# A change to a kernel

A Trainium2 kernel in raw Bass. Each change is traced through the code before it is run; then its result is given, and at the end why.

## The inputs

From the reference program:

~~~python
kernel_name = 'mk_conv_seq_d2_conv_nchw512_d00502'
_drawn_inputs = setup_inputs
def setup_inputs(seed: int = 0):
    np.random.seed(seed)
    _w = jnp.asarray
    def _rec_inputs():
        import jax
        import jax.numpy as jnp
        _gk = jax.random.key(seed)
        x = -9.26e-05 + 0.9999 * jax.random.normal(jax.random.fold_in(_gk, 1), (8, 512, 96, 96), jnp.float32)
        return x
    x = _rec_inputs()
    def _L0_conv_setup():
        import jax, jax.numpy as jnp
        import numpy as np
        N, C, H, W = (8, 512, 96, 96)
        CQK = C // 8
        NEG = -1e+30
        key = jax.random.key(seed)
        ks = jax.random.split(key, 8)
        s = 0.02
        return {'x': jax.random.normal(ks[0], (N, C, H, W), dtype=jnp.float32), 'wq': jax.random.normal(ks[1], (CQK, C), dtype=jnp.float32) * s, 'bq': jax.random.normal(ks[2], (CQK,), dtype=jnp.float32) * s, 'wk': jax.random.normal(ks[3], (CQK, C), dtype=jnp.float32) * s, 'bk': jax.random.normal(ks[4], (CQK,), dtype=jnp.float32) * s, 'wv': jax.random.normal(ks[5], (C, C), dtype=jnp.float32) * s, 'bv': jax.random.normal(ks[6], (C,), dtype=jnp.float32) * s, 'gamma': jnp.float32(0.5)}
    _L0_conv_all = _L0_conv_setup()
    _L0_conv_in = {k: v for k, v in _L0_conv_all.items() if k in ('wq', 'bq', 'wk', 'bk', 'wv', 'bv', 'gamma', )}
    del _L0_conv_all
    def _L1_conv_setup():
        import jax, jax.numpy as jnp
        import numpy as np
        import jax.scipy.linalg as jsl
        EPS = 0.001
        GROUP_SIZE = 16
        key = jax.random.key(seed)
        x = jax.random.normal(key, (32, 512, 56, 56), dtype=jnp.float32)
        return {'x': x}
    _L1_conv_all = _L1_conv_setup()
    _L1_conv_in = {k: v for k, v in _L1_conv_all.items() if k in ()}
    del _L1_conv_all
    return {
        "x": x,
        "L0_conv_wq": _L0_conv_in["wq"],
        "L0_conv_bq": _L0_conv_in["bq"],
        "L0_conv_wk": _L0_conv_in["wk"],
        "L0_conv_bk": _L0_conv_in["bk"],
        "L0_conv_wv": _L0_conv_in["wv"],
        "L0_conv_bv": _L0_conv_in["bv"],
        "L0_conv_gamma": _L0_conv_in["gamma"],
    }
def setup_inputs(seed=0):
    import zlib
    import numpy as np
    out = dict(_drawn_inputs(seed))
    spreads = {}
    factors = {'L0_conv_bq': 8.0, 'L0_conv_bk': 8.0, 'L0_conv_bv': 8.0}
    for name, (base, spread) in spreads.items():
        noise = np.random.default_rng([zlib.crc32(name.encode()), seed]).standard_normal(out[name].shape)
        drawn = base * np.exp(spread * noise) if base else spread * noise
        out[name] = jnp.asarray(drawn.astype(out[name].dtype))
    for name, factor in factors.items():
        out[name] = (out[name] * factor).astype(out[name].dtype)
    return out
~~~

## The kernel

This version passes the check below. Parts that the changes do not touch are left out, as marked.

~~~python
from contextlib import ExitStack
import numpy as np
import concourse.bass as bass
from concourse import mybir
def criss_cross_whitening_kernel(nc, x, wq_t, bq, wk_t, bk, wv_t, bv, gamma, out):
    F32 = mybir.dt.float32
    F16 = mybir.dt.float16
    F32R = mybir.dt.float32r
    ALU = mybir.AluOpType
    ACT = mybir.ActivationFunctionType
    AX = mybir.AxisListType
    ds = bass.ds
    N, C, H, W = x.shape
    P = 128
    HW = H * W
    D = wq_t.shape[1]
    KC = C // P
    TP = 256
    NT = HW // TP
    SUB = TP // P
    TQ = 512
    NQ = HW // TQ
    QS = 6
    R = 8
    NG = H // R
    LS = 128
    RT = 4
    NTR = 2 * H // RT
    TB = 512
    NB = HW // TB
    SB = TB // P
    GS, EPS = 16, 0.001
    GROUPS = C // GS
    BPC = P // GS
    GC = 2 * P + 2
    HALF_TOP = 2.0 ** 15
    ATT_UP = 2.0 ** 14
    assert NQ % QS == 0 and NB % 3 == 0 and NG % 3 == 0
    assert H == W and NT % 6 == 0 and NB % 2 == 0 and NG % 4 == 0 and H % R == 0 and KC % 2 == 0
    PAIR_V = 2 * NG
    PAIR_A = PAIR_V + NT
    PAIR_USES = PAIR_A + KC * 2 * NG
    READY_A = 2 * NG
    PAIR_READY = READY_A + KC * 2 * NG
    BANK_G = NTR
    BANK_USES = BANK_G + KC * NB
    UNITS = SUB * NT
    D_STAT = 8
    D_FAC = 10
    D_TURN = 12
    TPT = NTR // (NT - D_TURN)
    SUMS = 2 * NG // D_STAT
    ACC_LOADS = 2 * NG // 4
    Y_PIECE = 3 * TB
    Y_STORES = 2 * HW // Y_PIECE
    BIASED = NT + KC - 2
    SMALL = 6
    CHAIN0 = 3
    BOUNDS = 9
    assert TPT == 2 and SUMS * D_STAT == 2 * NG
    x_px = x.rearrange("n (k p) h w -> n p k (h w)", p=P)
    out_px = out.rearrange("n (k p) h w -> n k p (h w)", p=P)
    v_dram = nc.dram_tensor("v_dram", [N, KC, HW, 2, P], F16)
    y_dram = nc.dram_tensor("y_dram", [N, KC, P, HW], F32)
# ... lines 65 to 67 left out
    gram_dram = nc.dram_tensor("gram_dram", [C, GC], F32)
    wmat_dram = nc.dram_tensor("wmat_dram", [GROUPS, GS, GS], F32)
    wbias_dram = nc.dram_tensor("wbias_dram", [GROUPS, GS], F32)
    ctx = ExitStack()
    with ctx:
        def sb(name, shape):
            return ctx.enter_context(nc.sbuf_tensor(name, shape, F32))
        def sem(name):
            return ctx.enter_context(nc.semaphore(name))
        qk = sb("qk", [P, 2, HW])
        att = sb("att", [P, 2, HW])
        wqk = sb("wqk", [P, KC, 2 * D])
        wv_hi = ctx.enter_context(nc.sbuf_tensor("wv_hi", [P, KC, C], F32R))
        wv_lo = ctx.enter_context(nc.sbuf_tensor("wv_lo", [P, KC, C], F32R))
        xt = sb("xt", [P, 2, KC, TP])
        xs = ctx.enter_context(nc.sbuf_tensor("xs", [P, 2, 2, KC, P], F32R))
        vbuf = ctx.enter_context(nc.sbuf_tensor("vbuf", [P, 2 * R * 2 * P], F16))
        ytr = ctx.enter_context(nc.sbuf_tensor("ytr", [P, 2, SB, GC], F16))
# ... lines 86 to 92 left out
        off_diag = sb("off_diag", [H, H])
        stat = sb("stat", [P, 10, H])
        gram_sb = sb("gram_sb", [P, KC, GC])
        cst = sb("cst", [P, 24])
        vout = vbuf[:, :].rearrange("p (u k s h c) -> p u k s h c", u=2, k=KC, s=SUB, h=2)
        xs_halves = xs[:, :, :, :, :].bitcast(F16).rearrange("p u h k c -> p u (h k c)")
        vin = [xs_halves[:, u, :].rearrange("p (r c) -> p r c", r=R) for u in range(2)]
        vin += [vbuf[:, u * R * 2 * P:(u + 1) * R * 2 * P].rearrange("p (r c) -> p r c", r=R) for u in range(2)]
        xq = att[:, :, :].rearrange("p o i -> p (o i)")[:, 0:QS * KC * TQ].rearrange("p (u k t) -> p u k t", u=QS, k=KC)
        wv_raw = qk[:, 0, 0:KC * C].rearrange("p (k c) -> p k c", k=KC)
        wv_gam = qk[:, 1, 0:KC * C].rearrange("p (k c) -> p k c", k=KC)
        wv_abs = qk[:, 0, KC * C:2 * KC * C].rearrange("p (k c) -> p k c", k=KC)
        ones_sq = qk[:, 1, KC * C:KC * C + P]
        bv_rep = qk[:, 1, KC * C + P:KC * C + P + C]
        q_lines = qk[0:D, 0, :].rearrange("p (y x) -> p y x", x=W)
        k_lines = qk[0:D, 1, :].rearrange("p (y x) -> p y x", x=W)
        q_ori = [q_lines, q_lines.rearrange("p y x -> p x y")]
        k_ori = [k_lines, k_lines.rearrange("p y x -> p x y")]
        att_lines = att[0:H, :, :].rearrange("p o (l i) -> p (o l) i", i=H)
        att_parts = att[0:H, :, :].bitcast(F16).rearrange("p o (l h i) -> p (o l) h i", h=2, i=H)
        att4 = att[0:H, :, :].rearrange("p o (l i) -> p o l i", i=H)
        acc4 = qk[:, :, :].rearrange("p u (y x) -> p u y x", x=W)
        max_r, sum_r, max_c, sum_c, joint, fac_ct, fac_r, fac_c = (stat[0:H, i, :] for i in range(8))
        factor = stat[0:H, 6:8, :].rearrange("p o l -> p (o l)")
        shifted = stat[0:H, 8:10, :]
        bias_qk, gam = cst[:, 0:1], cst[:, 1:2]
        w_norm, bv_top = cst[:, 2:3], cst[:, 3:4]
        out_bias = cst[:, 8:12]
        v_up, v_down, y_up, y_down, y_down2, x_top, v_top, y_top, x_col = (cst[:, i:i + 1] for i in range(12, 21))
        pair = ctx.enter_context(nc.psum_tensor("pair", [P, 2, 2, 512], F32))
        bank = ctx.enter_context(nc.psum_tensor("bank", [P, 2, 512], F32))
        gram_ps = ctx.enter_context(nc.psum_tensor("gram_ps", [P, 512], F32))
        stat_ps = ctx.enter_context(nc.psum_tensor("stat_ps", [P, 512], F32))
        agg_ps = [pair[:, 0, :, :], pair[:, 1, :, :], bank[:, :, :]]
        turn_ps = [bank[:, 0, :], bank[:, 1, :], stat_ps[:, :]]
        def lines(u, parts):
            return pair[0:parts, u, :, :].rearrange("p b (r i) -> p (b r) i", i=LS)[:, :, 0:H]
        def agg_lines(v):
            return agg_ps[v].rearrange("p b (r i) -> p (b r) i", i=LS)[:, :, 0:H]
        consts_loaded = sem("consts_loaded")
# ... lines 133 to 142 left out
        pair_free = sem("pair_free")
        qk_ready = sem("qk_ready")
        qk_free = sem("qk_free")
        bank_ready = sem("bank_ready")
        bank_high = sem("bank_high")
        bank_free = sem("bank_free")
        v_high = sem("v_high")
# ... lines 150 to 154 left out
        bounds_done = sem("bounds_done")
        biased = sem("biased")
# ... lines 157 to 159 left out
        exp_done = sem("exp_done")
        masked = sem("masked")
        sums_done = sem("sums_done")
        stat_t = sem("stat_t")
        shift_done = sem("shift_done")
        shift_exp = sem("shift_exp")
# ... lines 166 to 169 left out
        y_stored = [sem(f"y_stored{u}") for u in range(2)]
# ... lines 171 to 184 left out
        FT = 2304
        FN = HW // FT
        FB = 384
        HFB = FT // FB // 2
# ... lines 189 to 217 left out
                def load_x(t, u):
                    sp.dma_start(xt[:, u, :, :], x_px[n, :, :, ds(t * TP, TP)]).then_inc(x_loaded[u], 16)
# ... lines 220 to 281 left out
        def _(pool):
            pool.memset(ident[:, :], 1.0).then_inc(consts_made, 1)
            pool.memset(gram_sb[:, :, :], 0.0).then_inc(consts_made, 1)
            pool.memset(ones_sq, 1.0).then_inc(consts_made, 1)
            pool.memset(ones_row[:, :], 1.0).then_inc(consts_made, 1)
            pool.memset(off_diag[:, :], 1.0).then_inc(consts_made, 1)
            pool.wait_ge(consts_made, 5)
            pool.affine_select(out=ident[:, :], in_=ident[:, :], compare_op=ALU.is_equal, fill=0.0, base=0,
                               pattern=[[-1, P]], channel_multiplier=1).then_inc(consts_made, 1)
            pool.affine_select(out=off_diag[:, :], in_=off_diag[:, :], compare_op=ALU.not_equal, fill=0.0, base=0,
                               pattern=[[-1, H]], channel_multiplier=1).then_inc(consts_made, 1)
            pool.wait_ge(consts_made, 7)
            with pool.Fori(0, N) as n:
                def low_part(t, u, q):
                    pool.wait_ge(xs_hi, n * UNITS + t * SUB + (q + 1))
                    pool.tensor_tensor(xs[:, q, 1, :, :], xt[:, u, :, q::SUB], xs[:, q, 0, :, :].bitcast(F32),
                                       ALU.subtract).then_inc(xs_lo, 1)
                def stage(i, v):
                    pool.wait_ge(factors, n * 2 + 2)
                    pool.wait_ge(bank_ready, n * BANK_USES + i * TPT + (v + 1))
                    l = i * (TPT * RT) + v * RT
                    pool.tensor_tensor(pstage[:, v, :, :], att_lines[:, ds(l, RT), :],
                                       factor[:, ds(l, RT)].unsqueeze(2).broadcast_to([H, RT, H]),
                                       ALU.mult).then_inc(staged, 1)
                for q in range(SUB):
                    low_part(0, 0, q)
                with pool.Fori(0, NG) as g:
                    pool.wait_ge(exp_done, n * 2 * NG + g + (NG + 1))
                    cols = att4[:, 1, ds(g * R, R), :]
                    pool.tensor_tensor(cols, cols, off_diag[:, :].unsqueeze(1).broadcast_to([H, R, H]), ALU.mult).then_inc(masked, 1)
                with pool.Fori(0, D_TURN // 2) as j:
                    for u in (1, 0):
                        for q in range(SUB):
                            low_part(j * 2 + (2 - u), u, q)
                with pool.Fori(0, (NT - D_TURN) // 2 - 1) as j:
                    for u in range(2):
                        for v in range(TPT):
                            stage(j * 2 + u, v)
                        for q in range(SUB):
                            low_part(j * 2 + (D_TURN + u + 1), 1 - u, q)
                for v in range(TPT):
                    stage(NT - 2 - D_TURN, v)
                for q in range(SUB):
                    low_part(NT - 1, 1, q)
                for v in range(TPT):
                    stage(NT - 1 - D_TURN, v)
        @block.scalar
        def _(act):
            act.sem_inc(qk_free, 2)
            act.sem_inc(biased, 2)
            for u in range(2):
                act.sem_inc(v_stored[u], 16)
                act.sem_inc(y_stored[u], 16)
                act.sem_inc(out_stored[u], 16)
            act.sem_inc(fin_free[0], 2)
            act.wait_ge(weights_scaled, 1)
            nc.scalar.copy(wv_hi[:, :, :], wv_gam).then_inc(weights_hi, 1)
            nc.scalar.activation(wv_abs, wv_gam, ACT.Abs).then_inc(weights_abs, 1)
            with act.Fori(0, N) as n:
                def high_part(t, u, q, load):
                    act.wait_ge(x_loaded[u], n * (NT * 8) + load * 16)
                    act.wait_ge(unit_read, n * UNITS + t * SUB + (q + 3))
                    nc.scalar.copy(xs[:, q, 0, :, :], xt[:, u, :, q::SUB]).then_inc(xs_hi, 1)
                def split_next(t, u):
                    for q in range(SUB):
                        high_part(t + 1, 1 - u, q, load_of(t + 1, 1 - u))
                def load_of(t, u):
                    return t // 2 + 1
                def values_high(t, u, store):
                    act.wait_ge(unit_read, n * UNITS + t * SUB + (SUB + 4))
                    act.wait_ge(v_stored[u], n * (8 * NT) + store * 16 + 16)
                    nc.scalar.activation(vout[:, u, :, :, 0, :].rearrange("p k s c -> p s k c"),
                                         pair[:, u, :, :].rearrange("p s (k c) -> p s k c", c=P),
                                         ACT.Identity, scale=v_up).then_inc(v_high, 1)
                def store_v(t, u):
                    act.wait_ge(pair_free, n * PAIR_USES + t + (PAIR_V + 3))
                    act.dma_start(v_tile[n, ds(t * P, P), :, :],
                                  vout[:, u, :, :, :, :].rearrange("p k s h c -> p k (s h c)")).then_inc(v_stored[u], 16)
                def turned_high(i, v):
                    act.wait_ge(bank_ready, n * BANK_USES + i * TPT + (v + 3))
                    nc.scalar.activation(att_parts[:, ds(i * (TPT * RT) + v * RT, RT), 0, :],
                                         bank[0:H, v, 0:RT * H].rearrange("p (r i) -> p r i", i=H),
                                         ACT.Copy, scale=ATT_UP).then_inc(bank_high, 1)
                def residual(t, u):
                    for cc in range(2):
                        last = nc.scalar.activation(qk[:, cc, ds(t * TP, TP)], xt[:, u, cc, :], ACT.Identity,
                                                    bias=out_bias[:, cc:cc + 1])
                    last.then_inc(biased, 1)
                act.wait_ge(y_stored[0], n * (Y_STORES * 16) + 16)
                act.wait_ge(y_stored[1], n * (Y_STORES * 16) + 16)
                with act.Fori(0, NQ // 2) as j:
                    for u in range(2):
                        t = j * 2 + u
                        act.wait_ge(qk_ready, n * NQ + t + 1)
                        nc.scalar.activation(qk[0:D, 0, ds(t * TQ, TQ)], bank[0:D, u, :], ACT.Identity, bias=cst[0:D, 0:1])
                        nc.scalar.activation(qk[0:D, 1, ds(t * TQ, TQ)], bank[D:2 * D, u, :], ACT.Identity,
                                             bias=cst[D:2 * D, 0:1]).then_inc(qk_free, 1)
                for q in range(SUB):
                    high_part(0, 0, q, 1)
                with act.Fori(0, 2 * NG) as g:
                    act.wait_ge(pair_free, n * PAIR_USES + g + 3)
                    flat = att[0:H, :, :].rearrange("p o i -> p (o i)")[:, ds(g * R * H, R * H)]
                    nc.scalar.activation(flat, flat, ACT.Exp).then_inc(exp_done, 1)
                residual(0, 0)
                split_next(0, 0)
                values_high(0, 0, 0)
                with act.Fori(0, D_STAT // 2 - 1) as j:
                    for u in (1, 0):
                        t = j * 2 + (2 - u)
                        residual(t, u)
# ... lines 392 to 395 left out
                for t in range(D_STAT - 1, D_TURN):
                    if t == D_STAT:
                        act.wait_ge(shift_done, n * 2 + 2)
                        nc.scalar.activation(shifted, shifted, ACT.Exp).then_inc(shift_exp, 1)
                    residual(t, t % 2)
                    split_next(t, t % 2)
                    values_high(t, t % 2, t // 2)
# ... lines 403 to 462 left out
        def _(dve):
# ... lines 464 to 468 left out
            def link(ins):
                steps[0] += 1
                ins.then_inc(chain, 1)
                dve.wait_ge(chain, steps[0])
            dve.wait_ge(consts_loaded, 8 * 16)
            nc.vector.tensor_scalar(wv_gam, wv_raw, gam, None, ALU.mult).then_inc(weights_scaled, 1)
            nc.vector.memset(ytr[:, :, :, 2 * P:GC], 1.0)
            nc.vector.tensor_scalar(out_bias, out_bias, gam, None, ALU.mult)
            link(nc.vector.tensor_scalar(bv_rep, bv_rep, gam, None, ALU.mult))
            link(nc.vector.tensor_reduce(bv_top, bv_rep, AX.X, ALU.max, apply_absolute_value=True))
            dve.wait_ge(weights_hi, 1)
            nc.vector.tensor_tensor(wv_lo[:, :, :], wv_gam, wv_hi[:, :, :].bitcast(F32), ALU.subtract).then_inc(weights_lo, 1)
            dve.wait_ge(norm_ready, 1)
            link(nc.vector.tensor_reduce(w_norm, stat_ps[:, 0:C], AX.X, ALU.max))
            dve.wait_ge(consts_made, 7)
            with dve.Fori(0, N) as n:
                def values_low(t, u):
                    dve.wait_ge(v_high, n * NT + t + 1)
                    for q in range(SUB):
                        last = nc.vector.scalar_tensor_tensor(
                            vout[:, u, :, q, 1, :], pair[:, u, q, :].rearrange("p (k c) -> p k c", c=P), v_up,
                            vout[:, u, :, q, 0, :], ALU.mult, ALU.subtract)
                    last.then_inc(pair_free, 1)
                def turned_low(i, v):
                    dve.wait_ge(bank_high, n * BANK_USES + i * TPT + (v + 1))
                    l = i * (TPT * RT) + v * RT
                    nc.vector.scalar_tensor_tensor(
                        att_parts[:, ds(l, RT), 1, :], bank[0:H, v, 0:RT * H].rearrange("p (r i) -> p r i", i=H), ATT_UP,
                        att_parts[:, ds(l, RT), 0, :], ALU.mult, ALU.subtract).then_inc(bank_free, 1)
                def small(k, ins, base):
                    ins.then_inc(chain, 1)
                    dve.wait_ge(chain, n * (SMALL + BOUNDS) + (CHAIN0 + base + k))
                with dve.Fori(0, NQ // QS) as j:
                    for u in range(QS):
                        dve.wait_ge(xq_loaded[u], n * (NQ // QS * 16) + j * 16 + 16)
                        nc.vector.tensor_reduce(xmax[:, ds(j * QS + u, 1)], xq[:, u, :, :], AX.XY, ALU.max,
                                                apply_absolute_value=True).then_inc(x_seen, 1)
                dve.wait_ge(x_seen, n * NQ + NQ)
                nc.vector.tensor_reduce(x_col, xmax[:, :], AX.X, ALU.max).then_inc(bound_m, 1)
                dve.wait_ge(bound_t, n * 2 + 1)
                nc.vector.tensor_reduce(x_top[0:1, :], stat_ps[0:1, 0:P], AX.X, ALU.max).then_inc(bound_m, 1)
                dve.wait_ge(bound_t, n * 2 + 2)
                small(1, nc.vector.tensor_copy(x_top, stat_ps[:, P:P + 1]), 0)
                small(2, nc.vector.tensor_scalar(v_top, x_top, w_norm, 1e-20, ALU.mult, ALU.max), 0)
                small(3, nc.vector.tensor_scalar(y_top, x_top, v_top, bv_top, ALU.add, ALU.add), 0)
                small(4, nc.vector.reciprocal(v_up, v_top), 0)
                small(5, nc.vector.reciprocal(y_up, y_top), 0)
                small(6, nc.vector.tensor_scalar(v_up, v_up, HALF_TOP, None, ALU.mult), 0)
                small(7, nc.vector.tensor_scalar(y_up, y_up, HALF_TOP, None, ALU.mult), 0)
                small(8, nc.vector.tensor_scalar(y_down, y_top, 1.0 / HALF_TOP, None, ALU.mult), 0)
                small(9, nc.vector.tensor_scalar(v_down, v_top, 1.0 / (HALF_TOP * ATT_UP), None, ALU.mult), 0)
                nc.vector.tensor_tensor(y_down2, y_down, y_down, ALU.mult).then_inc(bounds_done, 1)
                for o in range(2):
                    mx = max_r if o == 0 else max_c
                    with dve.Fori(0, NG // 2) as g:
                        for u in range(2):
                            l = (g * 2 + u) * R
                            dve.wait_ge(pair_ready, n * PAIR_READY + g * 2 + (o * NG + u + 1))
                            nc.vector.tensor_reduce(mx[:, ds(l, R)], lines(u, H), AX.X, ALU.max).then_inc(group_max, 1)
                            dve.wait_ge(group_max, n * 2 * NG + g * 2 + (o * NG + u + 1))
                            nc.vector.tensor_tensor(att4[:, o, ds(l, R), :], lines(u, H),
                                                    mx[:, ds(l, R)].unsqueeze(2).broadcast_to([H, R, H]),
                                                    ALU.subtract).then_inc(pair_free, 1)
                for o in range(2):
                    with dve.Fori(0, D_STAT // 4) as j:
                        for u in range(2):
                            for e in range(SUMS):
                                g = j * (2 * SUMS) + (u * SUMS + e)
                                if o == 0:
                                    dve.wait_ge(exp_done, n * 2 * NG + g + 1)
                                else:
                                    dve.wait_ge(masked, n * NG + g + 1)
                                nc.vector.tensor_reduce((sum_r, sum_c)[o][:, ds(g * R, R)], att4[:, o, ds(g * R, R), :],
                                                        AX.X, ALU.add).then_inc(sums_done, 1)
                            values_low(j * 2 + (o * D_STAT // 2 + u), u)
                dve.wait_ge(stat_t, n * 2 + 1)
                max_ct, sum_ct, fac_ps = (stat_ps[0:H, i * H:(i + 1) * H] for i in range(3))
                small(1, nc.vector.tensor_tensor(joint, max_r, max_ct, ALU.max), BOUNDS)
                nc.vector.tensor_tensor(shifted[:, 0, :], max_r, joint, ALU.subtract).then_inc(shift_done, 1)
                nc.vector.tensor_tensor(shifted[:, 1, :], max_ct, joint, ALU.subtract).then_inc(shift_done, 1)
                dve.wait_ge(shift_exp, n + 1)
                nc.vector.tensor_tensor(fac_r, sum_r, shifted[:, 0, :], ALU.mult).then_inc(chain, 1)
                small(3, nc.vector.tensor_tensor(fac_ct, sum_ct, shifted[:, 1, :], ALU.mult), BOUNDS)
                small(4, nc.vector.tensor_tensor(joint, fac_r, fac_ct, ALU.add), BOUNDS)
                small(5, nc.vector.reciprocal(joint, joint), BOUNDS)
                nc.vector.tensor_tensor(fac_ct, shifted[:, 1, :], joint, ALU.mult).then_inc(chain, 1)
                nc.vector.tensor_tensor(fac_r, shifted[:, 0, :], joint, ALU.mult).then_inc(factors, 1)
                for t in range(D_STAT, D_FAC):
# ... lines 557 to 566 left out
                nc.vector.memset(ytr_slots[2][:, :, 2 * P:GC], 1.0)
                for cc in range(KC):
                    cu = cc % 2
                    ready = 2 + NT + max(cc - 1, 0)
                    for o in range(2):
                        with dve.Fori(0, NG // 3) as g:
                            if o == 0:
                                dve.wait_ge(biased, n * BIASED + ready)
                            else:
                                dve.wait_ge(pair_free, n * PAIR_USES + (PAIR_A + 2 + (2 * cc + 1) * NG))
                            for u in range(3):
                                dve.wait_ge(pair_ready, n * PAIR_READY + g * 3 + (READY_A + (2 * cc + o) * NG + u + 1))
                                l = (g * 3 + u) * R
                                dst = acc4[:, cu, ds(l, R), :] if o == 0 else acc4[:, cu, :, ds(l, R)].rearrange("p y r -> p r y")
                                nc.vector.scalar_tensor_tensor(dst, agg_lines(u), v_down, dst, ALU.mult, ALU.add).then_inc(pair_free, 1)
                    with dve.Fori(0, NB // 3) as j:
                        for u in range(3):
# ... lines 584 to 592 left out
            INV = 1.0 / (N * HW)
# ... lines 594 to 636 left out
        def _(pe):
# ... lines 638 to 643 left out
            pe.wait_ge(weights_abs, 1)
            for k in range(KC):
                last = nc.tensor.matmul(stat_ps[:, 0:C], ones_sq, wv_abs[:, k, :], start=k == 0, stop=k == KC - 1)
            last.then_inc(norm_ready, 1)
            with pe.Fori(0, N) as n:
                def project_v(t, u):
                    pe.wait_ge(pair_free, n * PAIR_USES + t + (PAIR_V + 1))
                    for q in range(SUB):
                        pe.wait_ge(xs_lo, n * UNITS + t * SUB + (q + 1))
                        terms = [(xs[:, q, a, k, :], w[:, k, :]) for k in range(KC)
                                 for a, w in ((1, wv_hi), (0, wv_lo), (0, wv_hi))]
                        for i, (lhs, rhs) in enumerate(terms):
                            last = nc.tensor.matmul(pair[:, u, q, :], lhs, rhs, start=i == 0, stop=i == len(terms) - 1)
                        last.then_inc(unit_read, 1)
                with pe.Fori(0, NQ // QS) as j:
                    for u in range(QS):
                        pe.wait_ge(xq_loaded[u], n * (NQ // QS * 16) + j * 16 + 16)
                        pe.wait_ge(bank_free, n * BANK_USES + 2)
                        pe.wait_ge(qk_free, n * NQ + j * QS + (u + 1))
                        for k in range(KC):
                            last = nc.tensor.matmul(bank[:, u % 2, :], wqk[:, k, :], xq[:, u, k, :], start=k == 0, stop=k == KC - 1)
                        last.then_inc(qk_ready, 1)
                pe.wait_ge(bound_m, n * 2 + 1)
                nc.tensor.transpose(stat_ps[0:1, 0:P], x_col, ident[:, :]).then_inc(bound_t, 1)
                pe.wait_ge(bound_m, n * 2 + 2)
                nc.tensor.matmul(stat_ps[:, P:P + 1], ones_row[:, :], x_top[0:1, :], start=True, stop=True).then_inc(bound_t, 1)
                for e in range(2 * NG):
                    o, g = divmod(e, NG)
                    if e == 0:
                        pe.wait_ge(qk_free, n * NQ + (NQ + 2))
                    pe.wait_ge(pair_free, n * PAIR_USES + (e + 1))
                    for r in range(R):
                        last = nc.tensor.matmul(lines(e % 2, H)[:, r, :], q_ori[o][:, g * R + r, :],
                                                k_ori[o][:, g * R + r, :], start=True, stop=True)
                    last.then_inc(pair_ready, 1)
                with pe.Fori(0, D_STAT // 2) as j:
                    for u in range(2):
                        project_v(j * 2 + u, u)
                pe.wait_ge(sums_done, n * 2 * NG + 2 * NG)
                nc.tensor.transpose(stat_ps[0:H, 0:H], max_c, ident[0:H, 0:H])
                nc.tensor.transpose(stat_ps[0:H, H:2 * H], sum_c, ident[0:H, 0:H]).then_inc(stat_t, 1)
                for t in range(D_STAT, D_FAC):
                    project_v(t, t % 2)
                pe.wait_ge(chain, n * (SMALL + BOUNDS) + (CHAIN0 + BOUNDS + 6))
                nc.tensor.transpose(stat_ps[0:H, 2 * H:3 * H], fac_ct, ident[0:H, 0:H]).then_inc(stat_t, 1)
                for t in range(D_FAC, D_TURN):
                    project_v(t, t % 2)
# ... lines 691 to 718 left out
                        def turn(b):
                            if b == 0:
                                pe.wait_ge(pair_free, n * PAIR_USES + cp * (4 * NG) + (PAIR_A + 2 + (cu + 1) * 2 * NG))
                            pe.wait_ge(bank_free, n * BANK_USES + cp * (2 * NB) + (BANK_G + cu * NB + max(b, 2)))
                            for s in range(SB):
                                last = nc.tensor.transpose(turn_ps[b % 3][:, s * P:(s + 1) * P],
                                                           qk[:, cu, (b * SB + s) * P:(b * SB + s + 1) * P], ident[:, :])
                            last.then_inc(bank_ready, 1)
                        def products(b):
                            if b == 0:
                                pe.wait_ge(gram_added, n * KC + cp * 2 + (cu + 1))
                            pe.wait_ge(bank_free, n * BANK_USES + cp * (2 * NB) + (BANK_G + cu * NB + b + 3))
                            for s in range(SB):
                                nc.tensor.matmul(gram_ps[:, 0:GC], ytr_slots[b % 3][:, s, 0:P], ytr_slots[b % 3][:, s, :],
                                                 start=b == 0 and s == 0, stop=False, skip_group_check=True)
                                last = nc.tensor.matmul(gram_ps[:, 2 * P:GC], ytr_slots[b % 3][:, s, P:2 * P], ytr_slots[b % 3][:, s, 2 * P:GC],
                                                        start=False, stop=b == NB - 1 and s == SB - 1, skip_group_check=True)
                            last.then_inc(ytr_free, 1)
# ... lines 737 to 754 left out
def kernel(**inputs):
# ... lines 756 to 768 left out
    args = [nc.dram_tensor(name, a.shape, mybir.dt.from_np(a.dtype), kind="ExternalInput").ap()
            for name, a in arrays.items()]
    out = nc.dram_tensor("out", arrays["x"].shape, mybir.dt.float32, kind="ExternalOutput")
# ... lines 772 to 775 left out
~~~

## The check

Each version is built for the chip and then run in the instruction-level simulator with its race detector on. The run must end, and the outputs must be finite and agree with the reference within bounds. A version can fail by a data race, a semaphore race, a deadlock, NaN or inf, wrong values, a read of memory that it has not written, or a refusal by the build. The simulator fills memory that was never written with NaN and refuses most reads of bytes that still belong to an earlier tile.

## Change 1, to the kernel above

~~~diff
--- before.py
+++ after.py
@@ -18,7 +18,7 @@
     TP = 256
     NT = HW // TP
     SUB = TP // P
-    TQ = 512
+    TQ = 384
     NQ = HW // TQ
     QS = 6
     R = 8
@@ -35,7 +35,9 @@
     GC = 2 * P + 2
     HALF_TOP = 2.0 ** 15
     ATT_UP = 2.0 ** 14
-    assert NQ % QS == 0 and NB % 3 == 0 and NG % 3 == 0
+    QP = 6
+    PX = HW // QP
+    assert NG % QP == 0 and NQ % QS == 0 and NB % 3 == 0 and NG % 3 == 0
     assert H == W and NT % 6 == 0 and NB % 2 == 0 and NG % 4 == 0 and H % R == 0 and KC % 2 == 0
     PAIR_V = 2 * NG
     PAIR_A = PAIR_V + NT
@@ -49,15 +51,16 @@
     D_FAC = 10
     D_TURN = 12
     TPT = NTR // (NT - D_TURN)
-    SUMS = 2 * NG // D_STAT
+    V_FIRST = 2
+    SUMS = 2 * NG // (D_STAT - V_FIRST)
     ACC_LOADS = 2 * NG // 4
     Y_PIECE = 3 * TB
     Y_STORES = 2 * HW // Y_PIECE
-    BIASED = NT + KC - 2
+    BIASED = NT - V_FIRST + KC - 2
     SMALL = 6
-    CHAIN0 = 3
-    BOUNDS = 9
-    assert TPT == 2 and SUMS * D_STAT == 2 * NG
+    CHAIN0 = 5
+    BOUNDS = 14
+    assert TPT == 2 and SUMS * (D_STAT - V_FIRST) == 2 * NG and NG % SUMS == 0
     x_px = x.rearrange("n (k p) h w -> n p k (h w)", p=P)
     out_px = out.rearrange("n (k p) h w -> n k p (h w)", p=P)
     v_dram = nc.dram_tensor("v_dram", [N, KC, HW, 2, P], F16)
@@ -93,21 +96,24 @@
         off_diag = sb("off_diag", [H, H])
         stat = sb("stat", [P, 10, H])
         gram_sb = sb("gram_sb", [P, KC, GC])
-        cst = sb("cst", [P, 24])
+        cst = sb("cst", [P, 26])
         vout = vbuf[:, :].rearrange("p (u k s h c) -> p u k s h c", u=2, k=KC, s=SUB, h=2)
         xs_halves = xs[:, :, :, :, :].bitcast(F16).rearrange("p u h k c -> p u (h k c)")
         vin = [xs_halves[:, u, :].rearrange("p (r c) -> p r c", r=R) for u in range(2)]
         vin += [vbuf[:, u * R * 2 * P:(u + 1) * R * 2 * P].rearrange("p (r c) -> p r c", r=R) for u in range(2)]
-        xq = att[:, :, :].rearrange("p o i -> p (o i)")[:, 0:QS * KC * TQ].rearrange("p (u k t) -> p u k t", u=QS, k=KC)
+        xq = att[:, 0, 0:QS * KC * TQ].rearrange("p (u k t) -> p u k t", u=QS, k=KC)
         wv_raw = qk[:, 0, 0:KC * C].rearrange("p (k c) -> p k c", k=KC)
         wv_gam = qk[:, 1, 0:KC * C].rearrange("p (k c) -> p k c", k=KC)
         wv_abs = qk[:, 0, KC * C:2 * KC * C].rearrange("p (k c) -> p k c", k=KC)
         ones_sq = qk[:, 1, KC * C:KC * C + P]
         bv_rep = qk[:, 1, KC * C + P:KC * C + P + C]
-        q_lines = qk[0:D, 0, :].rearrange("p (y x) -> p y x", x=W)
-        k_lines = qk[0:D, 1, :].rearrange("p (y x) -> p y x", x=W)
-        q_ori = [q_lines, q_lines.rearrange("p y x -> p x y")]
-        k_ori = [k_lines, k_lines.rearrange("p y x -> p x y")]
+        qk_raw = att[:, 1, :]
+        qk_hi, qk_swap, qk_lo = (qk[:, :, :].rearrange("p u i -> p (u i)").bitcast(F16)[:, i * HW:(i + 1) * HW] for i in range(3))
+        wqk_abs = qk[:, 1, KC * C + P + C:KC * C + P + C + KC * 2 * D].rearrange("p (k d) -> p k d", k=KC)
+        bqk_abs = qk[:, 1, KC * C + P + C + KC * 2 * D:KC * C + P + C + KC * 2 * D + 1]
+        def qk_line(part, side, o, l):
+            grid = part[side * D:(side + 1) * D, :].rearrange("p (y x) -> p y x", x=W)
+            return grid[:, l, :] if o == 0 else grid[:, :, l]
         att_lines = att[0:H, :, :].rearrange("p o (l i) -> p (o l) i", i=H)
         att_parts = att[0:H, :, :].bitcast(F16).rearrange("p o (l h i) -> p (o l) h i", h=2, i=H)
         att4 = att[0:H, :, :].rearrange("p o (l i) -> p o l i", i=H)
@@ -119,6 +125,8 @@
         w_norm, bv_top = cst[:, 2:3], cst[:, 3:4]
         out_bias = cst[:, 8:12]
         v_up, v_down, y_up, y_down, y_down2, x_top, v_top, y_top, x_col = (cst[:, i:i + 1] for i in range(12, 21))
+        qk_up, e_down, qk_top = (cst[:, i:i + 1] for i in range(21, 24))
+        wqk_norm, bqk_sum = cst[:, 24:25], cst[:, 25:26]
         pair = ctx.enter_context(nc.psum_tensor("pair", [P, 2, 2, 512], F32))
         bank = ctx.enter_context(nc.psum_tensor("bank", [P, 2, 512], F32))
         gram_ps = ctx.enter_context(nc.psum_tensor("gram_ps", [P, 512], F32))
@@ -143,6 +151,10 @@
         pair_free = sem("pair_free")
         qk_ready = sem("qk_ready")
         qk_free = sem("qk_free")
+        qk_high = sem("qk_high")
+        qk_low = sem("qk_low")
+        qk_swapped = sem("qk_swapped")
+        edge_loaded = sem("edge_loaded")
         bank_ready = sem("bank_ready")
         bank_high = sem("bank_high")
         bank_free = sem("bank_free")
@@ -303,13 +315,14 @@
                     pool.tensor_tensor(pstage[:, v, :, :], att_lines[:, ds(l, RT), :],
                                        factor[:, ds(l, RT)].unsqueeze(2).broadcast_to([H, RT, H]),
                                        ALU.mult).then_inc(staged, 1)
-                for q in range(SUB):
-                    low_part(0, 0, q)
+                for t in range(V_FIRST + 1):
+                    for q in range(SUB):
+                        low_part(t, t % 2, q)
                 with pool.Fori(0, NG) as g:
                     pool.wait_ge(exp_done, n * 2 * NG + g + (NG + 1))
                     cols = att4[:, 1, ds(g * R, R), :]
                     pool.tensor_tensor(cols, cols, off_diag[:, :].unsqueeze(1).broadcast_to([H, R, H]), ALU.mult).then_inc(masked, 1)
-                with pool.Fori(0, D_TURN // 2) as j:
+                with pool.Fori(V_FIRST // 2, D_TURN // 2) as j:
                     for u in (1, 0):
                         for q in range(SUB):
                             low_part(j * 2 + (2 - u), u, q)
@@ -328,7 +341,7 @@
         @block.scalar
         def _(act):
             act.sem_inc(qk_free, 2)
-            act.sem_inc(biased, 2)
+            act.sem_inc(biased, 4)
             for u in range(2):
                 act.sem_inc(v_stored[u], 16)
                 act.sem_inc(y_stored[u], 16)
@@ -336,6 +349,8 @@
             act.sem_inc(fin_free[0], 2)
             act.wait_ge(weights_scaled, 1)
             nc.scalar.copy(wv_hi[:, :, :], wv_gam).then_inc(weights_hi, 1)
+            nc.scalar.activation(wqk_abs, wqk[:, :, :], ACT.Abs)
+            nc.scalar.activation(bqk_abs, bias_qk, ACT.Abs)
             nc.scalar.activation(wv_abs, wv_gam, ACT.Abs).then_inc(weights_abs, 1)
             with act.Fori(0, N) as n:
                 def high_part(t, u, q, load):
@@ -353,8 +368,8 @@
                     nc.scalar.activation(vout[:, u, :, :, 0, :].rearrange("p k s c -> p s k c"),
                                          pair[:, u, :, :].rearrange("p s (k c) -> p s k c", c=P),
                                          ACT.Identity, scale=v_up).then_inc(v_high, 1)
-                def store_v(t, u):
-                    act.wait_ge(pair_free, n * PAIR_USES + t + (PAIR_V + 3))
+                def store_v(t, u, place=PAIR_V):
+                    act.wait_ge(pair_free, n * PAIR_USES + t + (place + 3))
                     act.dma_start(v_tile[n, ds(t * P, P), :, :],
                                   vout[:, u, :, :, :, :].rearrange("p k s h c -> p k (s h c)")).then_inc(v_stored[u], 16)
                 def turned_high(i, v):
@@ -367,25 +382,48 @@
                         last = nc.scalar.activation(qk[:, cc, ds(t * TP, TP)], xt[:, u, cc, :], ACT.Identity,
                                                     bias=out_bias[:, cc:cc + 1])
                     last.then_inc(biased, 1)
-                act.wait_ge(y_stored[0], n * (Y_STORES * 16) + 16)
-                act.wait_ge(y_stored[1], n * (Y_STORES * 16) + 16)
                 with act.Fori(0, NQ // 2) as j:
                     for u in range(2):
                         t = j * 2 + u
                         act.wait_ge(qk_ready, n * NQ + t + 1)
-                        nc.scalar.activation(qk[0:D, 0, ds(t * TQ, TQ)], bank[0:D, u, :], ACT.Identity, bias=cst[0:D, 0:1])
-                        nc.scalar.activation(qk[0:D, 1, ds(t * TQ, TQ)], bank[D:2 * D, u, :], ACT.Identity,
-                                             bias=cst[D:2 * D, 0:1]).then_inc(qk_free, 1)
+                        nc.scalar.activation(qk_raw[:, ds(t * TQ, TQ)], bank[:, u, 0:TQ], ACT.Identity, bias=bias_qk).then_inc(qk_free, 1)
                 for q in range(SUB):
                     high_part(0, 0, q, 1)
+                def qk_parts(i):
+                    nc.scalar.activation(qk_hi[:, i * PX:(i + 1) * PX], qk_raw[:, i * PX:(i + 1) * PX],
+                                         ACT.Identity, scale=qk_up).then_inc(qk_high, 1)
+                def swap(i):
+                    act.wait_ge(qk_high, n * QP + (i + 1))
+                    for a in range(2):
+                        act.dma_start(qk_swap[a * D:(a + 1) * D, i * PX:(i + 1) * PX],
+                                      qk_hi[(1 - a) * D:(2 - a) * D, i * PX:(i + 1) * PX]).then_inc(qk_swapped, 16)
+                act.wait_ge(y_stored[0], n * (Y_STORES * 16) + 16)
+                act.wait_ge(y_stored[1], n * (Y_STORES * 16) + 16)
+                act.wait_ge(qk_free, n * NQ + (NQ + 2))
+                act.wait_ge(bounds_done, n + 1)
+                for t in range(V_FIRST):
+                    for i in range(t * QP // V_FIRST, (t + 1) * QP // V_FIRST):
+                        qk_parts(i)
+                        if i > 0:
+                            swap(i - 1)
+                    split_next(t, t % 2)
+                    values_high(t, t % 2, 0)
+                swap(QP - 1)
+                for t in range(V_FIRST):
+                    store_v(t, t % 2, 0)
                 with act.Fori(0, 2 * NG) as g:
-                    act.wait_ge(pair_free, n * PAIR_USES + g + 3)
+                    act.wait_ge(pair_free, n * PAIR_USES + g + (V_FIRST + 3))
                     flat = att[0:H, :, :].rearrange("p o i -> p (o i)")[:, ds(g * R * H, R * H)]
-                    nc.scalar.activation(flat, flat, ACT.Exp).then_inc(exp_done, 1)
-                residual(0, 0)
-                split_next(0, 0)
-                values_high(0, 0, 0)
-                with act.Fori(0, D_STAT // 2 - 1) as j:
+                    nc.scalar.activation(flat, flat, ACT.Exp, scale=e_down[0:H, :]).then_inc(exp_done, 1)
+                act.dma_start(qk[:, :, 0:V_FIRST * TP], x_px[n, :, 0:2, 0:V_FIRST * TP]).then_inc(edge_loaded, 16)
+                residual(V_FIRST, 0)
+                split_next(V_FIRST, 0)
+                values_high(V_FIRST, 0, 1)
+                act.wait_ge(edge_loaded, n * 16 + 16)
+                for cc in range(2):
+                    nc.scalar.activation(qk[:, cc, 0:V_FIRST * TP], qk[:, cc, 0:V_FIRST * TP], ACT.Identity,
+                                         bias=out_bias[:, cc:cc + 1])
+                with act.Fori(V_FIRST // 2, D_STAT // 2 - 1) as j:
                     for u in (1, 0):
                         t = j * 2 + (2 - u)
                         residual(t, u)
@@ -396,7 +434,7 @@
                 for t in range(D_STAT - 1, D_TURN):
                     if t == D_STAT:
                         act.wait_ge(shift_done, n * 2 + 2)
-                        nc.scalar.activation(shifted, shifted, ACT.Exp).then_inc(shift_exp, 1)
+                        nc.scalar.activation(shifted, shifted, ACT.Exp, scale=e_down[0:H, :]).then_inc(shift_exp, 1)
                     residual(t, t % 2)
                     split_next(t, t % 2)
                     values_high(t, t % 2, t // 2)
@@ -480,6 +518,8 @@
             nc.vector.tensor_tensor(wv_lo[:, :, :], wv_gam, wv_hi[:, :, :].bitcast(F32), ALU.subtract).then_inc(weights_lo, 1)
             dve.wait_ge(norm_ready, 1)
             link(nc.vector.tensor_reduce(w_norm, stat_ps[:, 0:C], AX.X, ALU.max))
+            link(nc.vector.tensor_reduce(wqk_norm, gram_ps[:, 0:2 * D], AX.X, ALU.max))
+            link(nc.vector.tensor_scalar(bqk_sum, gram_ps[:, 2 * D:2 * D + 1], 1e-20, None, ALU.max))
             dve.wait_ge(consts_made, 7)
             with dve.Fori(0, N) as n:
                 def values_low(t, u):
@@ -510,14 +550,26 @@
                 dve.wait_ge(bound_t, n * 2 + 2)
                 small(1, nc.vector.tensor_copy(x_top, stat_ps[:, P:P + 1]), 0)
                 small(2, nc.vector.tensor_scalar(v_top, x_top, w_norm, 1e-20, ALU.mult, ALU.max), 0)
-                small(3, nc.vector.tensor_scalar(y_top, x_top, v_top, bv_top, ALU.add, ALU.add), 0)
-                small(4, nc.vector.reciprocal(v_up, v_top), 0)
-                small(5, nc.vector.reciprocal(y_up, y_top), 0)
-                small(6, nc.vector.tensor_scalar(v_up, v_up, HALF_TOP, None, ALU.mult), 0)
-                small(7, nc.vector.tensor_scalar(y_up, y_up, HALF_TOP, None, ALU.mult), 0)
-                small(8, nc.vector.tensor_scalar(y_down, y_top, 1.0 / HALF_TOP, None, ALU.mult), 0)
-                small(9, nc.vector.tensor_scalar(v_down, v_top, 1.0 / (HALF_TOP * ATT_UP), None, ALU.mult), 0)
+                small(3, nc.vector.tensor_scalar(qk_top, x_top, wqk_norm, bqk_sum, ALU.mult, ALU.add), 0)
+                small(4, nc.vector.reciprocal(qk_up, qk_top), 0)
+                small(5, nc.vector.tensor_scalar(qk_up, qk_up, HALF_TOP, None, ALU.mult), 0)
+                small(6, nc.vector.tensor_scalar(e_down, qk_top, 1.0 / HALF_TOP, None, ALU.mult), 0)
+                small(7, nc.vector.tensor_tensor(e_down, e_down, e_down, ALU.mult), 0)
+                small(8, nc.vector.tensor_scalar(y_top, x_top, v_top, bv_top, ALU.add, ALU.add), 0)
+                small(9, nc.vector.reciprocal(v_up, v_top), 0)
+                small(10, nc.vector.reciprocal(y_up, y_top), 0)
+                small(11, nc.vector.tensor_scalar(v_up, v_up, HALF_TOP, None, ALU.mult), 0)
+                small(12, nc.vector.tensor_scalar(y_up, y_up, HALF_TOP, None, ALU.mult), 0)
+                small(13, nc.vector.tensor_scalar(y_down, y_top, 1.0 / HALF_TOP, None, ALU.mult), 0)
+                small(14, nc.vector.tensor_scalar(v_down, v_top, 1.0 / (HALF_TOP * ATT_UP), None, ALU.mult), 0)
                 nc.vector.tensor_tensor(y_down2, y_down, y_down, ALU.mult).then_inc(bounds_done, 1)
+                dve.wait_ge(qk_free, n * NQ + (NQ + 2))
+                for t in range(V_FIRST):
+                    for i in range(t * QP // V_FIRST, (t + 1) * QP // V_FIRST):
+                        dve.wait_ge(qk_high, n * QP + (i + 1))
+                        nc.vector.scalar_tensor_tensor(qk_lo[:, i * PX:(i + 1) * PX], qk_raw[:, i * PX:(i + 1) * PX], qk_up,
+                                                       qk_hi[:, i * PX:(i + 1) * PX], ALU.mult, ALU.subtract).then_inc(qk_low, 1)
+                    values_low(t, t % 2)
                 for o in range(2):
                     mx = max_r if o == 0 else max_c
                     with dve.Fori(0, NG // 2) as g:
@@ -529,18 +581,16 @@
                             nc.vector.tensor_tensor(att4[:, o, ds(l, R), :], lines(u, H),
                                                     mx[:, ds(l, R)].unsqueeze(2).broadcast_to([H, R, H]),
                                                     ALU.subtract).then_inc(pair_free, 1)
-                for o in range(2):
-                    with dve.Fori(0, D_STAT // 4) as j:
-                        for u in range(2):
-                            for e in range(SUMS):
-                                g = j * (2 * SUMS) + (u * SUMS + e)
-                                if o == 0:
-                                    dve.wait_ge(exp_done, n * 2 * NG + g + 1)
-                                else:
-                                    dve.wait_ge(masked, n * NG + g + 1)
-                                nc.vector.tensor_reduce((sum_r, sum_c)[o][:, ds(g * R, R)], att4[:, o, ds(g * R, R), :],
-                                                        AX.X, ALU.add).then_inc(sums_done, 1)
-                            values_low(j * 2 + (o * D_STAT // 2 + u), u)
+                for t in range(V_FIRST, D_STAT):
+                    for e in range(SUMS):
+                        o, g = divmod((t - V_FIRST) * SUMS + e, NG)
+                        if o == 0:
+                            dve.wait_ge(exp_done, n * 2 * NG + (g + 1))
+                        else:
+                            dve.wait_ge(masked, n * NG + (g + 1))
+                        nc.vector.tensor_reduce((sum_r, sum_c)[o][:, g * R:(g + 1) * R], att4[:, o, g * R:(g + 1) * R, :],
+                                                AX.X, ALU.add).then_inc(sums_done, 1)
+                    values_low(t, t % 2)
                 dve.wait_ge(stat_t, n * 2 + 1)
                 max_ct, sum_ct, fac_ps = (stat_ps[0:H, i * H:(i + 1) * H] for i in range(3))
                 small(1, nc.vector.tensor_tensor(joint, max_r, max_ct, ALU.max), BOUNDS)
@@ -567,7 +617,7 @@
                 nc.vector.memset(ytr_slots[2][:, :, 2 * P:GC], 1.0)
                 for cc in range(KC):
                     cu = cc % 2
-                    ready = 2 + NT + max(cc - 1, 0)
+                    ready = 4 + NT - V_FIRST + max(cc - 1, 0)
                     for o in range(2):
                         with dve.Fori(0, NG // 3) as g:
                             if o == 0:
@@ -644,10 +694,13 @@
             pe.wait_ge(weights_abs, 1)
             for k in range(KC):
                 last = nc.tensor.matmul(stat_ps[:, 0:C], ones_sq, wv_abs[:, k, :], start=k == 0, stop=k == KC - 1)
+            for k in range(KC):
+                nc.tensor.matmul(gram_ps[:, 0:2 * D], ones_sq, wqk_abs[:, k, :], start=k == 0, stop=k == KC - 1)
+            last = nc.tensor.matmul(gram_ps[:, 2 * D:2 * D + 1], ones_sq, bqk_abs, start=True, stop=True)
             last.then_inc(norm_ready, 1)
             with pe.Fori(0, N) as n:
-                def project_v(t, u):
-                    pe.wait_ge(pair_free, n * PAIR_USES + t + (PAIR_V + 1))
+                def project_v(t, u, place=PAIR_V):
+                    pe.wait_ge(pair_free, n * PAIR_USES + t + (place + 1))
                     for q in range(SUB):
                         pe.wait_ge(xs_lo, n * UNITS + t * SUB + (q + 1))
                         terms = [(xs[:, q, a, k, :], w[:, k, :]) for k in range(KC)
@@ -661,22 +714,29 @@
                         pe.wait_ge(bank_free, n * BANK_USES + 2)
                         pe.wait_ge(qk_free, n * NQ + j * QS + (u + 1))
                         for k in range(KC):
-                            last = nc.tensor.matmul(bank[:, u % 2, :], wqk[:, k, :], xq[:, u, k, :], start=k == 0, stop=k == KC - 1)
+                            last = nc.tensor.matmul(bank[:, u % 2, 0:TQ], wqk[:, k, :], xq[:, u, k, :], start=k == 0, stop=k == KC - 1)
                         last.then_inc(qk_ready, 1)
                 pe.wait_ge(bound_m, n * 2 + 1)
                 nc.tensor.transpose(stat_ps[0:1, 0:P], x_col, ident[:, :]).then_inc(bound_t, 1)
                 pe.wait_ge(bound_m, n * 2 + 2)
                 nc.tensor.matmul(stat_ps[:, P:P + 1], ones_row[:, :], x_top[0:1, :], start=True, stop=True).then_inc(bound_t, 1)
+                for t in range(V_FIRST):
+                    project_v(t, t % 2, 0)
                 for e in range(2 * NG):
                     o, g = divmod(e, NG)
-                    if e == 0:
-                        pe.wait_ge(qk_free, n * NQ + (NQ + 2))
-                    pe.wait_ge(pair_free, n * PAIR_USES + (e + 1))
+                    if e < NG and e % (NG // QP) == 0:
+                        pe.wait_ge(qk_low, n * QP + (e // (NG // QP) + 1))
+                        pe.wait_ge(qk_swapped, n * (32 * QP) + (e // (NG // QP) + 1) * 32)
+                    pe.wait_ge(pair_free, n * PAIR_USES + (V_FIRST + e + 1))
                     for r in range(R):
-                        last = nc.tensor.matmul(lines(e % 2, H)[:, r, :], q_ori[o][:, g * R + r, :],
-                                                k_ori[o][:, g * R + r, :], start=True, stop=True)
+                        l = g * R + r
+                        terms = [(qk_line(qk_lo, 0, o, l), qk_line(qk_swap, 0, o, l)),
+                                 (qk_line(qk_swap, 1, o, l), qk_line(qk_lo, 1, o, l)),
+                                 (qk_line(qk_hi, 0, o, l), qk_line(qk_swap, 0, o, l))]
+                        for i, (q, k) in enumerate(terms):
+                            last = nc.tensor.matmul(lines(e % 2, H)[:, r, :], q, k, start=i == 0, stop=i == 2)
                     last.then_inc(pair_ready, 1)
-                with pe.Fori(0, D_STAT // 2) as j:
+                with pe.Fori(V_FIRST // 2, D_STAT // 2) as j:
                     for u in range(2):
                         project_v(j * 2 + u, u)
                 pe.wait_ge(sums_done, n * 2 * NG + 2 * NG)
~~~

### Trace

**Step 1. The diff, hunk by hunk.**
- `TQ` 512 to 384. H = W = 96, so HW = 9216 and `NQ` = 24.
- `QP = 6`, `PX = 1536`.
- `V_FIRST = 2`, `SUMS` = 24/6 = 4, `BIASED` = 36, `CHAIN0 = 5`, `BOUNDS = 14`.
- `cst` widens to 26 columns.
- `xq` moves to `att[:, 0]` and `qk_raw` to `att[:, 1]`. fp16 `qk_hi`, `qk_swap`, `qk_lo` lie over `qk`, with `wqk_abs` and `bqk_abs` in `qk[:, 1]`.
- New semaphores: `qk_high`, `qk_low`, `qk_swapped`, `edge_loaded`.
- Pool: low parts of tiles 0 to 2 come first.
- Scalar: `biased` starts at 4, Abs of q/k weights, raw projection, parts, swap DMAs, two early value tiles, scaled Exp, edge load.
- Vector: two more links, 14 bounds, `qk_lo`, early `values_low`, new sums loop.
- Tensor: norms in `gram_ps`, early `project_v`, three fp16 products per score line.

**Step 2. Shapes and space.** `xq` takes 6·4·384 = 9216 elements, exactly `att[:, 0]`. `qk` viewed as fp16 has 36864 columns and the three parts use 27648. `wqk_abs` covers columns 2688 to 3199 of `qk[:, 1]`, `bqk_abs` column 3200, clear of `bv_rep` (2176 to 2687). The asserts hold: 12 % 6, 24 % 6, 4·6 = 24, 12 % 4. `cst` grows 8 bytes.

**Step 3. Are the setup norms ordered?** Scalar waits `weights_scaled`, which follows `consts_loaded` on Vector. That `wqk` and `bq` are among the eight loads is in left-out lines. `weights_abs` is on the last of the three Abs activations. The TensorE matmuls complete in order, so `norm_ready` covers both PSUM banks. The `gram_ps` groups run one after another in disjoint columns. Links: `bv_rep`, `bv_top`, `w_norm`, `wqk_norm`, `bqk_sum`, five, equal to `CHAIN0`. There are fourteen `small` calls, equal to `BOUNDS`. `e_down` is ready before `bounds_done`, which Scalar waits for.

**Step 4. Can the `pair` counts let a slot be overwritten?** The waits imply a start value of 2 (the line is not printed). Tile 0 waits for 1 and tile 1 for 2. Score e=0 waits `V_FIRST + e + 1` = 3, met when tile 0 is freed. e=12 waits 15, e=23 waits 26. `project_v(2)` waits 2+24+1 = 27, when score 22, the last user of slot 0, is freed. Exp of g=0 waits 5 = 2+2+1 and g=23 waits 28. `store_v(t, u, 0)` waits t+3. All agree.

**Step 5. Do the early tiles deadlock?** Scalar's `high_part(2, 0, 0)` needs `unit_read` 7; the other waits imply a start of 4, so it needs three units, the third being tile 1's first. TensorE issues tile 1 before any score and its low part comes from Pool's opening loop. Vector passes `qk_high` 1 to 3 before `values_low(0, 0)`, in Scalar's order. Pool resumes at j=1 with tile 3. Scalar resumes at t=3 after `residual(2, 0)`. No cycle shows.

**Step 6. The `biased` count.** Residuals run for tiles 2 to 35, 34 increments plus KC−2 = 2, which is `BIASED` 36. Start 4 plus 34 gives 38 = `4 + NT - V_FIRST`. Tile t has residual count t+3, the same as before. The loader's waits are left out.

**Step 7. Reuse of `att` and `qk`.** `qk_raw` is written after `qk_ready`, which follows the previous image's TensorE reads of `att`. Vector overwrites `att[:, 1]` with scores only after its own reads and all six `qk_high`. Scalar waits for both `y_stored` before writing `qk_hi`, and Vector's `qk_lo` follows through `qk_high`. The edge DMA is issued after `pair_free` 28, so every score has been read. Its single DMA per image makes `edge_loaded` n·16+16 exact. The in-place bias precedes the last `biased` increment. This reuse closes.

**Step 8. Are the score terms right?** `qk_swap[0:64]` holds k high and `qk_swap[64:128]` q high. The terms are q_lo·k_hi, q_hi·k_lo, q_hi·k_hi. The dropped lo·lo is about 2^-22 relative. The bound holds |value|·`qk_up` at 32768 or less, inside fp16, and `e_down` = (top/2^15)² undoes both scales. Arithmetic is sound.

**Step 9. Does one score group stay in one row tile?** Terms 0 and 2 use partitions 0 to 63; term 1 uses `side` 1, partitions 64 to 127. All write the same 96 columns of one `pair` bank with no wait between. The Trainium skill's PSUM page says different row tiles may not write one bank at once and software must synchronise them. The old kernel used only partitions 0 to 63. This is a real hazard on the chip. The printed lines do not show whether the checker models it.

**Step 10. Can the `qk_swapped` waits be met by the wrong DMAs?** Each `swap(i)` issues two DMAs, both with `.then_inc(qk_swapped, 16)`. Six calls make twelve DMAs on one semaphore, 192 per image, matching `32 * QP`, so the total is right. TensorE waits for intermediate values: 32 at e=0, 64 at e=2, 128 at e=6, 192 at e=10.

For e=0, `swap(0)` is issued after `qk_parts(1)` and `swap(1)` after `qk_parts(2)`. Between them Scalar waits only for `qk_high`; it never waits for `qk_swapped`. So four DMAs may be in flight before the first has landed. A value of 32 can be made of part of `swap(0)` and part of `swap(1)`.

**Step 11. Does another wait close it?** At e=0 TensorE also waits `qk_low` 1, which concerns Vector and not the DMA. The early `project_v(0)` and `project_v(1)` delay TensorE, but only in time. Between `swap(1)` and `swap(2)` the tile-0 value work stands, with waits on `x_loaded`, `unit_read` and `v_stored`; none names the swap. Even `swap(0)` against `swap(1)` stays open. Sharing the Scalar queue does not help: the DMA page of the Trainium skill says completion is not FIFO per issuing engine, and that two in-flight DMAs sharing a semaphore can satisfy a wait early. It asks for one semaphore per in-flight slot, which `x_loaded[u]`, `xq_loaded[u]` and `v_stored[u]` do follow. At e=10 the value 192 is the full total and is sound; the five earlier waits are not.

**Step 12. Weighing.** The forecast is a semaphore race on `qk_swapped`: waits at 32, 64, 96, 128 and 160 can be met by increments from later swaps. It is present from the first image's first score, on the structure alone. The same hole leaves `qk_swap` reads unordered with the DMA writes, as a consequence. The row-tile sharing of a PSUM bank comes second, since it starts at the following matmuls and its detection is less certain. Counts, slots, scales and space otherwise agree.

Verdict before the run: it fails with a semaphore race (chance of passing: 14 in 100).

### Result

The version failed with a semaphore race.

~~~text
SemaphoreRace: PE (I-4599) waits for semaphore $122 qk_swapped >= 32, which can be met by Activation (I-1558) (incremented it to 16), Activation (I-1559) (incremented it to 32) and also by Activation (I-1583) (incremented it to 80), Activation (I-1584) (incremented it to 96): on hardware the wait may pass after either.
~~~

## Trying a fix

Steps 10 and 11 found this. PE (I-4599) waits for `qk_swapped >= 32`; Activation I-1558 and I-1559 bring 16 and 32, but I-1583 and I-1584 (80, 96) can also meet it. Each piece needs its own semaphore, which keeps the scores starting piece by piece.

~~~diff
--- before.py
+++ after.py
@@ -154,5 +154,5 @@
         qk_high = sem("qk_high")
         qk_low = sem("qk_low")
-        qk_swapped = sem("qk_swapped")
+        qk_swapped = [sem(f"qk_swapped{i}") for i in range(QP)]
         edge_loaded = sem("edge_loaded")
         bank_ready = sem("bank_ready")
@@ -397,5 +397,5 @@
                     for a in range(2):
                         act.dma_start(qk_swap[a * D:(a + 1) * D, i * PX:(i + 1) * PX],
-                                      qk_hi[(1 - a) * D:(2 - a) * D, i * PX:(i + 1) * PX]).then_inc(qk_swapped, 16)
+                                      qk_hi[(1 - a) * D:(2 - a) * D, i * PX:(i + 1) * PX]).then_inc(qk_swapped[i], 16)
                 act.wait_ge(y_stored[0], n * (Y_STORES * 16) + 16)
                 act.wait_ge(y_stored[1], n * (Y_STORES * 16) + 16)
@@ -727,5 +727,5 @@
                     if e < NG and e % (NG // QP) == 0:
                         pe.wait_ge(qk_low, n * QP + (e // (NG // QP) + 1))
-                        pe.wait_ge(qk_swapped, n * (32 * QP) + (e // (NG // QP) + 1) * 32)
+                        pe.wait_ge(qk_swapped[e // (NG // QP)], n * 32 + 32)
                     pe.wait_ge(pair_free, n * PAIR_USES + (V_FIRST + e + 1))
                     for r in range(R):
~~~

Each semaphore now gets exactly two DMAs per image, and the wait asks for both, so no other piece can meet it. The next image's swaps follow the wait through `pair_free`. Five more semaphores are taken, likely within the 256 on the core, of which some are reserved. The larger risks are faults that the race hid: the row tiles of step 9 in one PSUM bank, and the left-out loader's waits on `biased`. A pass is somewhat likelier than not. Chance of passing: 66 in 100.

The patched version failed with a data race.

~~~text
PsumBankConflict: PSUM bank conflict (core 0): PE WRITE(pair) and the earlier PE WRITE(pair) both use PSUM bank 0, partitions 0-31, and nothing orders them: the earlier instruction is PE instruction #156 and engine PE is only synchronized with PE instructions through #131. PSUM collision: two Tensor Engine matmuls from different row tiles (stationary operands at SBUF partitions 0 and 64, tiling mode 64x128) write the same PSUM bank quadrant (partitions 0-95 and 0-95) without ordering. The PE array runs different row tiles of one tiling mode concurrently; on trn2 this is NRT error 1004 (PSUM_COLLISION) at 4 or more fp32 columns per matmul and silently wrong sums at 1-2 columns. Order the two with a semaphore wait, or put them on different banks. (neuron-cc's scheduler fences such pairs, in a pass concourse does not run; Tile serializes the accesses to each PSUM bank.)
[cut]
~~~

### A second try, on top of the first

The race on `qk_swapped` is gone and the fault of step 9, which it hid, now shows. Two PE writes of `pair`, bank 0, partitions 0-95, have stationary operands at SBUF partitions 0 and 64, and PE is ordered only through #131; the message is cut after that. Terms 0 and 2 take `side` 0, term 1 takes `side` 1, and all three accumulate into one line. The added term `(qk_line(qk_swap, 1, o, l), qk_line(qk_lo, 1, o, l))` set it off. A repair must order the row tiles, use one, or put their writes on different banks. Semaphores would need two fences per line. Moving low k to partitions 0 to 63 needs none: a fourth fp16 part fills `qk` exactly, 4·9216 = 36864, and replaces the DMA of high q.

~~~diff
--- before.py
+++ after.py
@@ -109,5 +109,5 @@
         bv_rep = qk[:, 1, KC * C + P:KC * C + P + C]
         qk_raw = att[:, 1, :]
-        qk_hi, qk_swap, qk_lo = (qk[:, :, :].rearrange("p u i -> p (u i)").bitcast(F16)[:, i * HW:(i + 1) * HW] for i in range(3))
+        qk_hi, qk_swap, qk_lo, qk_lo_swap = (qk[:, :, :].rearrange("p u i -> p (u i)").bitcast(F16)[:, i * HW:(i + 1) * HW] for i in range(4))
         wqk_abs = qk[:, 1, KC * C + P + C:KC * C + P + C + KC * 2 * D].rearrange("p (k d) -> p k d", k=KC)
         bqk_abs = qk[:, 1, KC * C + P + C + KC * 2 * D:KC * C + P + C + KC * 2 * D + 1]
@@ -395,7 +395,8 @@
                 def swap(i):
                     act.wait_ge(qk_high, n * QP + (i + 1))
-                    for a in range(2):
-                        act.dma_start(qk_swap[a * D:(a + 1) * D, i * PX:(i + 1) * PX],
-                                      qk_hi[(1 - a) * D:(2 - a) * D, i * PX:(i + 1) * PX]).then_inc(qk_swapped[i], 16)
+                    act.wait_ge(qk_low, n * QP + (i + 1))
+                    for dst, src in ((qk_swap, qk_hi), (qk_lo_swap, qk_lo)):
+                        act.dma_start(dst[0:D, i * PX:(i + 1) * PX],
+                                      src[D:2 * D, i * PX:(i + 1) * PX]).then_inc(qk_swapped[i], 16)
                 act.wait_ge(y_stored[0], n * (Y_STORES * 16) + 16)
                 act.wait_ge(y_stored[1], n * (Y_STORES * 16) + 16)
@@ -732,5 +733,5 @@
                         l = g * R + r
                         terms = [(qk_line(qk_lo, 0, o, l), qk_line(qk_swap, 0, o, l)),
-                                 (qk_line(qk_swap, 1, o, l), qk_line(qk_lo, 1, o, l)),
+                                 (qk_line(qk_hi, 0, o, l), qk_line(qk_lo_swap, 0, o, l)),
                                  (qk_line(qk_hi, 0, o, l), qk_line(qk_swap, 0, o, l))]
                         for i, (q, k) in enumerate(terms):
~~~

All three products now start at partition 0, one row tile, so queue order suffices. Each piece still gets two DMAs, 32 per image. The new Scalar wait on `qk_low` cannot close a cycle: Vector makes pieces 1 to 3 before `values_low(0, 0)` and 4 to 6 before `values_low(1, 1)`. The fourth part overlies columns from 4608 of `qk[:, 1]`, free until the scores end. What remains is a further hidden fault in left-out loader or residual lines. Chance of passing: 76 in 100.

The patched version passed the check.

The run confirms that both reported faults are gone and shows no other; the patched version was not run on a chip. The two patches together cure both. The second orders more than it must: `act.wait_ge(qk_low, n * QP + (i + 1))` stands before both DMAs, though the one from `qk_hi` does not need it. "Semaphores would need two fences per line" holds for the printed term order; alternating that order between lines would need about one.

## Why change 1 failed

The DMA page of the Trainium skill gives the first rule: with two DMAs in flight on one semaphore, an intermediate count does not show that the earlier has landed. The second run brought out another fault, under the rule of the skill's PSUM page: different row tiles may not write one bank × quadrant at the same time, and software must order them. Queue order is not enough there. Before the change no swap DMA existed, and `q_lines` and `k_lines` both lay on partitions 0 to 63, so the scores used one row tile.

A chip would be harmed by both: TensorE could multiply stale `qk_swap` bytes, and the colliding matmuls could raise the PSUM collision error.

The trace in hindsight. The forecast was right, and steps 10 and 11 decided it. The first result settled only the wait at 32. Its counts 80 and 96 point likely to `swap(2)`, the same hole as the `swap(0)` against `swap(1)` of those steps. Step 9 also held: once the race was gone, the checker reported the row tiles, so the doubt in steps 9 and 12 about its detection is answered. The patched version has all three terms on partitions 0 to 63. Steps 3 to 6 rested partly on left-out lines: the loads, the start values of `pair_free` and `unit_read`, and the loader's waits. The pass showed no fault in them.

To carry over. When a change adds a series of DMAs on one semaphore and a consumer waits for intermediate totals, check that each later DMA's increment is ordered after that wait, or after the increments that the wait counts; otherwise give each piece its own semaphore, or wait for the full total of what is in flight. When it adds matmuls that write a PSUM bank and quadrant already in use by matmuls of the same tiling mode, check also that they keep to the same row tile, or that a wait or an explicit drain orders the tiles, or move their output to another bank or quadrant.
